# A change to a kernel

A Trainium2 kernel in Tile for eight cores. Each change is traced through the code before it is run; then its result is given, and at the end why.

## The inputs

From the reference program:

~~~python
kernel_name = 'mk_prb_d1_jaxref_r8_9a3f7e'
_drawn_inputs = setup_float32
def setup_float32(seed: int=0):
    np.random.seed(seed)
    _w = jnp.asarray
    def _L0_attn_setup():
        import jax, jax.numpy as jnp
        import numpy as np
        B, S, E, H = (4, 256, 128, 16)
        D = E // H
        def _split_heads(x):
            b, s, _ = x.shape
            return x.reshape(b, s, H, D).transpose(0, 2, 1, 3)
        key = jax.random.key(0)
        ks = jax.random.split(key, 6)
        scale = 1.0 / np.sqrt(E)
        return {'inputs': jax.random.normal(ks[0], (B, S, E), dtype=jnp.float32), 'Wq': jax.random.normal(ks[1], (E, E), dtype=jnp.float32) * scale, 'bq': jnp.zeros((E,), dtype=jnp.float32), 'Wk': jax.random.normal(ks[2], (E, E), dtype=jnp.float32) * scale, 'bk': jnp.zeros((E,), dtype=jnp.float32), 'Wv': jax.random.normal(ks[3], (E, E), dtype=jnp.float32) * scale, 'bv': jnp.zeros((E,), dtype=jnp.float32), 'Wo': jax.random.normal(ks[4], (E, E), dtype=jnp.float32) * scale, 'bo': jnp.zeros((E,), dtype=jnp.float32)}
    _L0_attn_in = _L0_attn_setup()
    def _L0_ffn_setup():
        import jax, jax.numpy as jnp
        import numpy as np
        TOP_K = 2
        key = jax.random.key(0)
        k0, k1, k2, k3, k4 = jax.random.split(key, 5)
        B, S, D, H, E = (4, 256, 128, 256, 8)
        x = jax.random.normal(k0, (B, S, D), dtype=jnp.float32)
        router_w = jax.random.normal(k1, (E, D), dtype=jnp.float32) * D ** (-0.5)
        w_gate = jax.random.normal(k2, (E, D, H), dtype=jnp.float32) * D ** (-0.5)
        w_up = jax.random.normal(k3, (E, D, H), dtype=jnp.float32) * D ** (-0.5)
        w_down = jax.random.normal(k4, (E, H, D), dtype=jnp.float32) * H ** (-0.5)
        return {'x': x, 'router_w': router_w, 'w_gate': w_gate, 'w_up': w_up, 'w_down': w_down}
    _L0_ffn_in = _L0_ffn_setup()
    _d = {'L0_attn_inputs': _L0_attn_in['inputs'], 'L0_attn_Wq': _L0_attn_in['Wq'], 'L0_attn_bq': _L0_attn_in['bq'], 'L0_attn_Wk': _L0_attn_in['Wk'], 'L0_attn_bk': _L0_attn_in['bk'], 'L0_attn_Wv': _L0_attn_in['Wv'], 'L0_attn_bv': _L0_attn_in['bv'], 'L0_attn_Wo': _L0_attn_in['Wo'], 'L0_attn_bo': _L0_attn_in['bo'], 'L0_ffn_router_w': _L0_ffn_in['router_w'], 'L0_ffn_w_gate': _L0_ffn_in['w_gate'], 'L0_ffn_w_up': _L0_ffn_in['w_up'], 'L0_ffn_w_down': _L0_ffn_in['w_down']}
    _x0 = _d['L0_attn_inputs']
    _d['L0_attn_inputs'] = jax.random.normal(jax.random.fold_in(jax.random.key(0), 1), (4, 1024, 128), dtype=_x0.dtype)
    del _x0
    return _d
def setup_float32(seed=0):
    import zlib
    import numpy as np
    out = dict(_drawn_inputs(seed))
    spreads = {'L0_attn_bq': (0.0, 0.8),
     'L0_attn_bk': (0.0, 0.8),
     'L0_attn_bv': (0.0, 0.1),
     'L0_attn_bo': (0.0, 0.1)}
    factors = {}
    for name, (base, spread) in spreads.items():
        noise = np.random.default_rng([zlib.crc32(name.encode()), seed]).standard_normal(out[name].shape)
        drawn = base * np.exp(spread * noise) if base else spread * noise
        out[name] = jnp.asarray(drawn.astype(out[name].dtype))
    for name, factor in factors.items():
        out[name] = (out[name] * factor).astype(out[name].dtype)
    return out
def setup_inputs():
    return {k: jnp.asarray(v).astype(jnp.bfloat16) for k, v in setup_float32(0).items()}
~~~

## The kernel

This version passes the check below.

~~~python
import concourse.bass as bass
from concourse import mybir
from concourse.libnrt import (
    PhysicalAddress,
    get_dma_mask_from_physical,
    logical_to_physical_core_id,
)
F32 = mybir.dt.float32
BF16 = mybir.dt.bfloat16
I32 = mybir.dt.int32
ALU = mybir.AluOpType
ACT = mybir.ActivationFunctionType
AX = mybir.AxisListType
SAFE_SCORE = 70.0
def input_shard_spec():
    return {"L0_attn_inputs": (("core_a", "core_b"), "hbm", None)}
def _constants(nc, cp):
    ident = cp.tile([128, 128], BF16, name="ident")
    nc.gpsimd.memset(ident[:], 1.0)
    nc.gpsimd.affine_select(
        out=ident[:], in_=ident[:], compare_op=ALU.is_equal, fill=0.0,
        base=0, pattern=[[-1, 128]], channel_multiplier=1,
    )
    scr = cp.tile([128, 2], F32, name="scr")
    nc.gpsimd.memset(scr[:], 1e-5)
    vext = cp.tile([128, 8, 16, 9], BF16, name="vext")
    nc.gpsimd.memset(vext[:, :, :, 8:9], 1.0)
    recv = cp.tile([128, 8, 512], BF16, name="recv")
    nc.gpsimd.memset(recv[:, 1:8].bitcast(F32), 0.0)
    xnTo = cp.tile([128, 512], BF16, name="xnTo")
    return ident, scr, vext, recv, xnTo
def kernel(tc, ins, outs):
    nc = tc.nc
    out = outs[0]
    x_in = ins["L0_attn_inputs"]
    Wq, Wk, Wv, Wo = (ins["L0_attn_" + n] for n in ("Wq", "Wk", "Wv", "Wo"))
    bq, bk, bv, bo = (ins["L0_attn_" + n] for n in ("bq", "bk", "bv", "bo"))
    rw, wg, wu, wd = (ins["L0_ffn_" + n] for n in ("router_w", "w_gate", "w_up", "w_down"))
    PE, DVE, POOL, SP, ACTE = (
        mybir.EngineType.PE,
        mybir.EngineType.DVE,
        mybir.EngineType.Pool,
        mybir.EngineType.SP,
        mybir.EngineType.Activation,
    )
    INV = 1.0 / (8.0**0.5)
    with (
        tc.sbuf_pool(name="const", bufs=1) as cp,
        tc.sbuf_pool(name="pp", bufs=6) as ppool,
        tc.sbuf_pool(name="hp", bufs=3) as hpool,
        tc.psum_pool(name="ps", bufs=3) as ps,
        tc.psum_pool(name="pw", bufs=1) as pw,
        tc.psum_pool(name="po", bufs=1) as po,
        tc.manual_schedule(),
        tc.collective(
            replica_groups=[list(range(8))],
            shared_outs=[(consts := _constants(nc, cp))[3][:], consts[4][:]], sems=4,
        ) as cc,
    ):
        ident, scr, vext, recv, xnTo = consts
        xs = cp.tile([128, 4, 128], BF16, name="xs")
        nc.sync.dma_start(out=xs[:], in_=x_in[0].rearrange("(p j) d -> p j d", j=4))
        wqk = cp.tile([128, 2, 128], BF16, name="wqk")
        wg_sb = cp.tile([128, 8, 256], BF16, name="wg_sb")
        nc.sync.dma_start(out=wg_sb[:, 0:2], in_=wg[0:2].rearrange("e d h -> d e h"))
        nc.sync.dma_start(out=wqk[:, 1], in_=Wk[:, :])
        nc.sync.dma_start(out=wqk[:, 0], in_=Wq[:, :])
        bqk = cp.tile([128, 2], BF16, name="bqk")
        nc.scalar.dma_start(out=bqk[:, 0:1], in_=bq[:].unsqueeze(1))
        nc.scalar.dma_start(out=bqk[:, 1:2], in_=bk[:].unsqueeze(1))
        nc.sync.dma_start(out=wg_sb[:, 2:8], in_=wg[2:8].rearrange("e d h -> d e h"))
        wvo = cp.tile([128, 2, 128], BF16, name="wvo")
        nc.sync.dma_start(out=wvo[:, 0], in_=Wv[:, :])
        bvo_bc = cp.tile([128, 2, 128], BF16, name="bvo_bc")
        nc.sync.dma_start(out=bvo_bc[:, 0], in_=bv[:].unsqueeze(0).to_broadcast([128, 128]))
        rw_sb = cp.tile([8, 128], BF16, name="rw_sb")
        nc.sync.dma_start(out=rw_sb[:], in_=rw[:, :])
        wu_sb = cp.tile([128, 8, 256], BF16, name="wu_sb")
        nc.sync.dma_start(out=bvo_bc[:, 1], in_=bo[:].unsqueeze(0).to_broadcast([128, 128]))
        wd_sb = cp.tile([128, 8, 2, 128], BF16, name="wd_sb")
        ones = cp.tile([128, 512], BF16, name="ones")
        nc.vector.memset(ones[:], 1.0)
        bcol = cp.tile([128, 2], F32, name="bcol")
        nc.scalar.activation(scr[:, 0:1], scr[:, 1:2], ACT.Sqrt)
        idv = ident[:].rearrange("p (g s d) -> p s g d", g=4, s=4)
        km = cp.tile([128, 4], F32, name="km")
        nc.vector.tensor_reduce(out=km[:], in_=idv, axis=AX.XY, op=ALU.add)
        kone = cp.tile([128, 5], F32, name="kone")
        nc.vector.tensor_reduce(out=kone[:, 0:4], in_=idv[:, :, :, 0], axis=AX.X, op=ALU.add)
        nc.vector.tensor_copy(out=kone[:, 4:5], in_=kone[:, 0:1])
        qm = cp.tile([128, 4], F32, name="qm")
        nc.vector.tensor_scalar(
            out=qm[:], in0=kone[:, 1:5], scalar1=-1.0, scalar2=1.0, op0=ALU.mult, op1=ALU.add
        )
        blk = cp.tile([128, 16], F32, name="blk")
        nc.vector.tensor_reduce(
            out=blk[:], in_=ident[:].rearrange("p (h d) -> p h d", d=8), axis=AX.X, op=ALU.add
        )
        warm = ps.tile([128, 2, 512], F32, name="warm", tag="s")
        for i in range(64):
            nc.tensor.matmul(warm[:, i % 2, 0:64], lhsT=ones[:, 0:128], rhs=ones[:, 0:64], start=True, stop=True)
        stats = cp.tile([128, 4, 6], F32, name="stats")
        mv = cp.tile([128, 4, 2], F32, name="mv")
        rstd = cp.tile([128, 4], F32, name="rstd")
        std = cp.tile([128, 4], F32, name="std")
        xn = cp.tile([128, 4, 128], BF16, name="xn")
        xnTm = cp.tile([128, 512], BF16, name="xnTm")
        xnT = (xnTm, xnTo)
        def ln_stats(a, b):
            for j in range(a, b):
                nc.vector.bn_stats(out=stats[:, j], in_=xs[:, j])
            for j in range(a, b):
                nc.vector.bn_aggr(out=mv[:, j], in_=stats[:, j])
            nc.scalar.activation(std[:, a:b], mv[:, a:b, 1], ACT.Sqrt, bias=scr[:, 1:2])
        def ln_apply(j):
            nc.vector.tensor_scalar(
                out=xn[:, j], in0=xs[:, j], scalar1=mv[:, j, 0:1], scalar2=rstd[:, j : j + 1],
                op0=ALU.subtract, op1=ALU.mult,
            )
        qc = cp.tile([128, 512], BF16, name="qc")
        kc = cp.tile([128, 2, 512], BF16, name="kc")
        qT = cp.tile([128, 4, 512], BF16, name="qT")
        kT = cp.tile([128, 4, 2, 512], BF16, name="kT")
        sg = cp.tile([128, 16, 512], BF16, name="sg")
        def xtrans(js, pool, tag):
            tp = pool.tile([128, len(js), 128], BF16, name="tp", tag=tag)
            for i, j in enumerate(js):
                nc.tensor.transpose(tp[:, i], xn[:, j], ident[:])
            return tp
        def proj(i, h, pool, tag):
            w = pool.tile([128, 512], F32, name="w", tag=tag)
            nc.tensor.matmul(w[:], lhsT=wqk[:, i], rhs=xnT[h][:], start=True, stop=True)
            return w
        def gate_silu(c0, nc_, t0, nt):
            gp = ps.tile([128, nc_, nt], F32, name="gp", tag="s")
            for c in range(c0, c0 + nc_):
                nc.tensor.matmul(
                    gp[:, c - c0], lhsT=wg_sb[:, c // 2, (c % 2) * 128 : (c % 2 + 1) * 128],
                    rhs=xnTm[:, t0 : t0 + nt], start=True, stop=True,
                )
            nc.scalar.activation(sg[:, c0 : c0 + nc_, t0 : t0 + nt], gp[:], ACT.Silu)
        def kset(s, h):
            nc.gpsimd.tensor_scalar(
                out=kT[:, s, h], in0=kc[:, h], scalar1=km[:, s : s + 1], scalar2=kone[:, s + 1 : s + 2],
                op0=ALU.mult, op1=ALU.add,
            )
        def qset(s):
            nc.gpsimd.tensor_scalar(
                out=qT[:, s], in0=qc[:], scalar1=qm[:, s : s + 1], scalar2=0.0, op0=ALU.mult, op1=ALU.add
            )
        def bias(eng, dst, w, i):
            eng.tensor_scalar(out=dst, in0=w[:], scalar1=1.0, scalar2=bcol[:, i : i + 1], op0=ALU.mult, op1=ALU.add)
        def arms():
            for arm in tc.SwitchCoreId([POOL], n=128):
                base = arm.logical - arm.logical % 8
                yield arm, arm.logical % 8, [
                    logical_to_physical_core_id(base + k, arm.node_id_4) % 128 for k in range(8)
                ]
        def swap():
            for arm, r, phys in arms():
                to = PhysicalAddress.from_phys(phys[r ^ 1], node_id=arm.node_id_4)
                cc.remote_dma(
                    xnTo[:], xnTm[:], remote_sem=cc.sems[3], pid=to.pnc, routing_id=to.rid,
                    dma_engine_mask=get_dma_mask_from_physical(phys[r], phys[r ^ 1]),
                )
                cc.wait_entry_barrier(synchronizes=[recv[:], xnTo[:]])
                cc.wait_inc(
                    cc.sems[3], get_dma_mask_from_physical(phys[r ^ 1], phys[r]).bit_count(), acquire=[xnTo[:]]
                )
        def flat(t):
            return t[:].rearrange("p j t -> p (j t)")
        xmT = cp.tile([128, 4, 128], BF16, name="xmT")
        rwT = cp.tile([128, 8], BF16, name="rwT")
        lgc = cp.tile([128, 5, 8], F32, name="lgc")
        lg = cp.tile([128, 4, 8], F32, name="lg")
        mw = cp.tile([128, 4, 8], F32, name="mw")
        mx8 = cp.tile([128, 4, 8], F32, name="mx8")
        rep = cp.tile([128, 4, 8], F32, name="rep")
        sel = cp.tile([128, 4, 8], F32, name="sel")
        th = cp.tile([128, 4, 8], F32, name="th")
        gs = cp.tile([128, 4], F32, name="gs")
        gate = cp.tile([128, 4, 8], BF16, name="gate")
        am = cp.tile([128, 3], F32, name="am")
        pr = cp.tile([128, 1], F32, name="pr")
        bmax = cp.tile([1, 1], F32, name="bmax")
        okf = cp.tile([1, 1], I32, name="okf")
        def amax(i, src):
            nc.vector.tensor_reduce(
                out=am[:, i : i + 1], in_=src, axis=AX.X, op=ALU.max, apply_absolute_value=True
            )
        def match(j):
            nc.vector.match_replace(out=rep[:, j], in_to_replace=mx8[:, j], in_values=lg[:, j], imm_value=-3.0e38)
        ln_stats(0, 2)
        ln_stats(2, 4)
        nc.scalar.copy(out=bcol[:], in_=bqk[:])
        nc.scalar.activation(scr[:, 0:1], scr[:, 1:2], ACT.Silu)
        nc.vector.reciprocal(rstd[:, 0:2], std[:, 0:2])
        ln_apply(0)
        ln_apply(1)
        nc.vector.reciprocal(rstd[:, 2:4], std[:, 2:4])
        ta = xtrans((0, 1), pw, "w")
        ln_apply(2)
        nc.vector.tensor_copy(out=xnTm[:, 0:256], in_=flat(ta))
        ln_apply(3)
        gate_silu(0, 4, 0, 256)
        tb = xtrans((2, 3), po, "o")
        nc.vector.tensor_copy(out=xnTm[:, 256:512], in_=flat(tb))
        swap()
        gate_silu(0, 4, 256, 256)
        ko = proj(1, 0, po, "o")
        cq = proj(0, 0, pw, "w")
        bias(nc.vector, kc[:, 0], ko, 1)
        bias(nc.vector, qc[:], cq, 0)
        gate_silu(4, 2, 0, 512)
        tr = pw.tile([128, 5, 128], BF16, name="tr", tag="w")
        for j in range(4):
            nc.tensor.transpose(tr[:, j], xs[:, j], ident[:])
        nc.tensor.transpose(tr[:, 4, 0:8], rw_sb[:], ident[0:8, 0:8])
        gate_silu(6, 2, 0, 512)
        nc.scalar.dma_start(out=wu_sb[:], in_=wu[:].rearrange("e d h -> d e h"))
        ko = proj(1, 1, po, "o")
        bias(nc.vector, kc[:, 1], ko, 1)
        nc.vector.tensor_copy(out=xmT[:], in_=tr[:, 0:4])
        nc.vector.tensor_copy(out=rwT[:], in_=tr[:, 4, 0:8])
        gate_silu(8, 2, 0, 512)
        w = pw.tile([128, 5, 8], F32, name="w", tag="w")
        for j in range(4):
            nc.tensor.matmul(w[:, j], lhsT=xmT[:, j], rhs=rwT[:], start=True, stop=True)
        nc.tensor.matmul(w[:, 4], lhsT=ones[:, 0:128], rhs=rwT[:], start=True, stop=True)
        amax(0, qc[:])
        amax(1, kc[:, 0])
        gate_silu(10, 2, 0, 512)
        nc.scalar.dma_start(out=wd_sb[:], in_=wd[:].rearrange("e (c p) d -> p e c d", p=128))
        nc.vector.tensor_copy(out=lgc[:], in_=w[:])
        amax(2, kc[:, 1])
        nc.vector.tensor_tensor(
            out=mw[:], in0=mv[:, :, 0].unsqueeze(2).to_broadcast([128, 4, 8]),
            in1=lgc[:, 4].unsqueeze(1).to_broadcast([128, 4, 8]), op=ALU.mult,
        )
        nc.vector.scalar_tensor_tensor(
            out=pr[:], in0=am[:, 1:2], scalar=am[:, 2:3], in1=am[:, 0:1], op0=ALU.max, op1=ALU.mult
        )
        nc.vector.tensor_tensor(out=lg[:], in0=lgc[:, 0:4], in1=mw[:], op=ALU.subtract)
        gate_silu(12, 2, 0, 512)
        nc.scalar.dma_start(out=wvo[:, 1], in_=Wo[:, :])
        gate_silu(14, 2, 0, 512)
        kset(0, 0)
        for s, h in ((0, -1), (1, 0), (1, -1), (0, 1), (1, 1), (2, 0), (2, 1), (2, -1), (3, 0), (3, 1), (3, -1)):
            qset(s) if h < 0 else kset(s, h)
        bd_ps = po.tile([1, 16], F32, name="bd_ps", tag="o")
        nc.tensor.matmul(bd_ps[:], lhsT=pr[:], rhs=blk[:], start=True, stop=True)
        nc.vector.tensor_tensor(
            out=lg[:], in0=lg[:], in1=rstd[:].unsqueeze(2).to_broadcast([128, 4, 8]), op=ALU.mult
        )
        nc.vector.reduce_max(out=bmax[:], in_=bd_ps[:], axis=AX.X)
        nc.vector.tensor_scalar(out=okf[:], in0=bmax[:], scalar1=SAFE_SCORE / INV, scalar2=None, op0=ALU.is_le)
        def vproj(h):
            w = (po if h else pw).tile([128, 512], F32, name="w", tag="o" if h else "w")
            for j in range(4):
                nc.tensor.matmul(
                    w[:, j * 128 : (j + 1) * 128], lhsT=xnT[h][:, j * 128 : (j + 1) * 128], rhs=wvo[:, 0],
                    start=True, stop=True,
                )
            return w
        def vbias(h, w):
            nc.vector.tensor_tensor(
                out=vext[:, 4 * h : 4 * h + 4, :, 0:8],
                in0=w[:].rearrange("p (b h d) -> p b h d", h=16, d=8),
                in1=bvo_bc[:, 0].rearrange("p (h d) -> p h d", d=8).unsqueeze(1).to_broadcast([128, 4, 16, 8]),
                op=ALU.add,
            )
        gT = cp.tile([8, 512], BF16, name="gT")
        gD = nc.dram_tensor("gD", [8, 512], BF16)
        gB = cp.tile([128, 8, 512], BF16, name="gB")
        xge = cp.tile([128, 8, 512], BF16, name="xge")
        xbo = cp.tile([128, 4, 128], F32, name="xbo")
        def gate_bc():
            w = pw.tile([8, 512], F32, name="w", tag="w")
            for j in range(4):
                nc.tensor.matmul(
                    w[:, j * 128 : (j + 1) * 128], lhsT=gate[:, j], rhs=ident[:], start=True, stop=True
                )
            nc.vector.tensor_copy(out=gT[:], in_=w[:])
            nc.sync.dma_start(out=gD[:], in_=gT[:])
            for e in range(0, 8, 4):
                nc.sync.dma_start(
                    out=gB[:, e : e + 4], in_=gD[e : e + 4].unsqueeze(0).to_broadcast([128, 4, 512])
                )
            nc.gpsimd.tensor_tensor(
                out=xbo[:], in0=xs[:], in1=bvo_bc[:, 1].unsqueeze(1).to_broadcast([128, 4, 128]), op=ALU.add
            )
        def scale_x(e):
            nc.vector.tensor_tensor(out=xge[:, e], in0=gB[:, e], in1=xnTm[:], op=ALU.mult)
        hT = cp.tile([128, 16, 512], BF16, name="hT")
        def up(c):
            w = pw.tile([128, 512], F32, name="w", tag="w")
            nc.tensor.matmul(
                w[:], lhsT=wu_sb[:, c // 2, (c % 2) * 128 : (c % 2 + 1) * 128],
                rhs=xnTm[:] if c < NPLAIN else xge[:, c // 2], start=True, stop=True,
            )
            nc.vector.tensor_tensor(out=hT[:, c], in0=sg[:, c], in1=w[:], op=ALU.mult)
        def scale_h(c):
            nc.gpsimd.tensor_tensor(out=hT[:, c], in0=hT[:, c], in1=gB[:, c // 2], op=ALU.mult)
        res = cp.tile([128, 4, 128], F32, name="res")
        accs = {}
        def down_mm(out, j, c, start, stop):
            nc.tensor.matmul(
                out, lhsT=hT[:, c, j * 128 : (j + 1) * 128], rhs=wd_sb[:, c // 2, c % 2],
                start=start, stop=stop, skip_group_check=True,
            )
        def down(hf, j, c, start=False, stop=False):
            if start:
                accs[hf] = pw.tile([128, 2, 128], F32, name="acc", tag="w")
            down_mm(accs[hf][:, j % 2], j, c, start, stop)
            if stop:
                nc.vector.tensor_tensor(
                    out=res[:, 2 * hf : 2 * hf + 2], in0=accs[hf][:], in1=xbo[:, 2 * hf : 2 * hf + 2], op=ALU.add
                )
        def down_o(c):
            down_mm(o_ps[0][:, 288:416], 0, c, False, False)
        def down_o_end():
            nc.vector.tensor_tensor(out=xbo[:, 0], in0=o_ps[0][:, 288:416], in1=xbo[:, 0], op=ALU.add)
        nc.scalar.activation(scr[:, 0:1], scr[:, 1:2], ACT.Exp)
        nc.scalar.activation(th[:], lg[:], ACT.Tanh, scale=0.5)
        NPLAIN = 4
        vw = [vproj(0), vproj(1)]
        pieces = [(slice(0, 2), slice(0, 128)), (slice(2, 4), slice(0, 64)), (slice(2, 4), slice(64, 128))]
        sizes = [256, 128, 128]
        quads = [(p, s, i) for p, n in enumerate(sizes) for s in range(4) for i in range(n // 64)]
        NQ = len(quads)
        last = {p: max(k for k, t in enumerate(quads) if t[0] == p) for p in range(3)}
        o_ps = {}
        outb = cp.tile([128, 4, 128], BF16, name="outb")
        at = cp.tile([128, 4, 16, 8], BF16, name="at")
        atT = cp.tile([128, 4, 128], BF16, name="atT")
        def scores(k, st=None):
            p, s, i = quads[k]
            n = sizes[p]
            tiles, rows = pieces[p]
            st = st or [ps.tile([128, 2, 512], F32, name="st", tag="s") for _ in range(2)]
            m = 512 // n
            for b in range(m):
                kb = m * i + b
                for g in range(4):
                    nc.tensor.matmul(
                        st[g // 2][:, g % 2, b * n : (b + 1) * n].rearrange("p (j r) -> p j r", j=2),
                        lhsT=kT[32 * g : 32 * g + 32, s, kb // 4, (kb % 4) * 128 : (kb % 4 + 1) * 128],
                        rhs=qT[32 * g : 32 * g + 32, s].rearrange("p (j r) -> p j r", j=4)[:, tiles, rows],
                        start=True, stop=True,
                    )
            return st
        nxt = scores(0)
        ok = nc.values_load(okf[0:1, 0:1], engines=[PE, DVE], min_val=0, max_val=1)
        with tc.If(ok == 0, preferred_fallthrough_block=False):
            for j in range(4):
                nm = hpool.tile([128, 4, 4, 32], BF16, name="nm")
                nc.vector.memset(nm[:], 0.0)
                for h in range(16):
                    g, s = divmod(h, 4)
                    r = 8 * ((s + 1) % 4)
                    sc = ps.tile([128, 2, 512], F32, name="sc", tag="s")
                    for kk in range(2):
                        nc.tensor.matmul(
                            sc[:, kk],
                            lhsT=qT[32 * g : 32 * g + 32, s, j * 128 : (j + 1) * 128],
                            rhs=kT[32 * g : 32 * g + 32, s, kk],
                            start=True, stop=True,
                        )
                    nc.vector.tensor_reduce(
                        out=nm[:, s, g, r : r + 1], in_=sc[:], axis=AX.XY, op=ALU.max, negate=True,
                    )
                nt = ps.tile([128, 4, 128], BF16, name="nt", tag="s")
                for s in range(4):
                    nc.tensor.transpose(nt[:, s], nm[:, s].rearrange("p g c -> p (g c)"), ident[:])
                nc.vector.tensor_tensor(
                    out=qT[:, :, j * 128 : (j + 1) * 128], in0=qT[:, :, j * 128 : (j + 1) * 128],
                    in1=nt[:], op=ALU.add,
                )
            scores(0, nxt)
        def pvmul(k, pts):
            p, s, i = quads[k]
            n = sizes[p]
            m = 512 // n
            nj, j0 = n // 128, (0, 2, 3)[p]
            fresh = p not in o_ps
            if fresh:
                o_ps[p] = po.tile([128, 512], F32, name="o_ps", tag="o")
            o4 = o_ps[p][:, 0 : 144 * nj].rearrange("p (j h d) -> p j h d", j=nj, h=16)
            for g in range(4):
                h = 4 * g + s
                for b in range(m):
                    for j in range(nj):
                        nc.tensor.matmul(
                            o4[:, j, h],
                            lhsT=pts[g // 2][:, g % 2, b * n + j * 128 : b * n + (j + 1) * 128],
                            rhs=vext[:, m * i + b, h],
                            start=fresh, stop=(k == last[p] and g == 3 and b == m - 1 and j == nj - 1),
                            skip_group_check=True,
                        )
                        fresh = False
            if i == n // 64 - 1:
                o = o4.rearrange("p j (g s) d -> p j g s d", s=4)[:, :, :, s]
                a = at[:, j0 : j0 + nj].rearrange("p j (g s) d -> p j g s d", s=4)[:, :, :, s]
                rl = hpool.tile([128, nj, 4, 1], F32, name="rl")
                nc.vector.reciprocal(rl[:], o[:, :, :, 8:9])
                nc.vector.tensor_tensor(
                    out=a, in0=o[:, :, :, 0:8], in1=rl[:].to_broadcast([128, nj, 4, 8]), op=ALU.mult
                )
        def attr(p):
            j0, nj = (0, 2, 3)[p], sizes[p] // 128
            atp = pw.tile([128, nj, 128], BF16, name="atp", tag="w")
            for j in range(nj):
                nc.tensor.transpose(atp[:, j], at[:, j0 + j].rearrange("p h d -> p (h d)"), ident[:])
            nc.vector.tensor_copy(out=atT[:, j0 : j0 + nj], in_=atp[:])
        def finish(p):
            tiles, rows = pieces[p]
            q0, n = (0, 256, 384)[p], sizes[p] // 2
            aT = atT[:].rearrange("p j t -> p (j t)")
            w = pw.tile([128, 2, 128], F32, name="w", tag="w")
            for j in range(2):
                nc.tensor.matmul(
                    w[rows, j], lhsT=aT[:, q0 + j * n : q0 + (j + 1) * n], rhs=wvo[:, 1], start=True, stop=True
                )
            nc.vector.tensor_tensor(out=outb[rows, tiles], in0=w[rows], in1=res[rows, tiles], op=ALU.add)
        ov = out[:].rearrange("b (h p j) d -> p (b h) (j d)", h=2, p=128, j=4)
        def gather(p):
            tiles, rows = pieces[p]
            cols = slice(tiles.start * 128, tiles.stop * 128)
            mine = outb[:].rearrange("p j d -> p (j d)")[rows, cols]
            nc.sync.dma_start(out=ov[rows, 0, cols], in_=mine)
            for arm, r, phys in arms():
                masks = [get_dma_mask_from_physical(phys[k], phys[0]) for k in range(8)]
                if r == 0:
                    cc.wait_inc(
                        cc.sems[p], sum(m.bit_count() for m in masks[1:]), acquire=[recv[rows, :, cols]]
                    )
                else:
                    to = PhysicalAddress.from_phys(phys[0], node_id=arm.node_id_4)
                    cc.remote_dma(
                        recv[rows, r, cols], mine,
                        remote_sem=cc.sems[p], pid=to.pnc, routing_id=to.rid, dma_engine_mask=masks[r],
                    )
            nc.sync.dma_start(out=ov[rows, 1:8, cols], in_=recv[rows, 1:8, cols])
        def gates():
            for j in range(4):
                nc.vector.max(out=mx8[:, j], in_=lg[:, j])
            vbias(0, vw[0])
            nc.vector.memset(mx8[:, :, 2:8], 3.0e38)
            for j in range(4):
                match(j)
            nc.vector.tensor_scalar(out=th[:], in0=th[:], scalar1=1.0, scalar2=0.5, op0=ALU.add, op1=ALU.mult)
            nc.vector.tensor_tensor(out=sel[:], in0=rep[:], in1=lg[:], op=ALU.not_equal)
            vbias(1, vw[1])
            nc.vector.tensor_tensor(out=th[:], in0=th[:], in1=sel[:], op=ALU.mult)
            nc.vector.reduce_sum(out=gs[:], in_=th[:], axis=AX.X)
            nc.vector.tensor_scalar_add(gs[:], gs[:], 1e-10)
            nc.vector.reciprocal(gs[:], gs[:])
            nc.vector.tensor_tensor(
                out=gate[:], in0=th[:], in1=gs[:].unsqueeze(2).to_broadcast([128, 4, 8]), op=ALU.mult
            )
        late = {
            1: [(gate_bc,)],
            2: [(up, 0)],
            3: [(up, 1)],
            4: [(up, 2)],
            5: [(up, 3)] + [(scale_x, e) for e in range(2, 5)],
            6: [(scale_h, c) for c in range(4)] + [(scale_x, e) for e in range(5, 8)],
        }
        ups = [(up, c) for c in range(NPLAIN, 16)]
        ahead = {9: (4, 5), 10: (6, 0), 11: (7, 1), 13: (2, 3, 8), 14: (9, 10), 15: (11,)}
        side = []
        for hf in range(2):
            units = [(j, c) for c in range(16) for j in (2 * hf, 2 * hf + 1) if j or c > 11]
            side += ["late"] + [(down, hf, j, c, i == 0, i == len(units) - 1) for i, (j, c) in enumerate(units)]
            if hf == 0:
                side += ["next", "late", (attr, 0), "next", "late", (finish, 0), (gather, 0), "next"]
            else:
                side += ["next", "late", (attr, 1), "next", "late", (finish, 1), (gather, 1)]
        def run(items, budget, late=True):
            while items and budget > 0:
                it = items[0]
                if it == "late" and not late:
                    return
                items.pop(0)
                if it == "next":
                    return
                if type(it) is tuple:
                    it[0](*it[1:])
                    budget -= it[0] is down
        gates()
        prev = None
        for k in range(NQ):
            sts, pts = nxt, []
            for st in sts:
                pt = ppool.tile([128, 2, 512], BF16, name="pt")
                nc.scalar.activation(pt[:], st[:], ACT.Exp, scale=INV)
                pts.append(pt)
            if prev is not None:
                pvmul(*prev)
                if prev[0] == last[0]:
                    down_o_end()
            prev = (k, pts)
            for c in ahead.get(k, ()):
                down_o(c)
            if not ups:
                run(side, 2, late=False)
            if k + 1 < NQ:
                nxt = scores(k + 1)
            for f, *a in late.get(k, []):
                f(*a)
            if k > NPLAIN + 1:
                if ups:
                    f, c = ups.pop(0)
                    f(c)
                else:
                    run(side, 4)
        assert not side
        pvmul(*prev)
        attr(2)
        finish(2)
        gather(2)
~~~

## The check

Each version is built for the chip and then run in the instruction-level simulator with its race detector on. The run must end, and the outputs must be finite and agree with the reference within bounds. A version can fail by a data race, a semaphore race, a deadlock, NaN or inf, wrong values, a read of memory that it has not written, or a refusal by the build. The simulator fills memory that was never written with NaN and refuses most reads of bytes that still belong to an earlier tile. Tile gives a tile its slot at its first write; tiles of one tag take their slots in the order in which the code first writes them, while other ready work may be reordered; a deadlock over slots is found when the kernel is built.

## Change 1, to the kernel above

~~~diff
--- before.py
+++ after.py
@@ -46,9 +46,9 @@
     INV = 1.0 / (8.0**0.5)
     with (
         tc.sbuf_pool(name="const", bufs=1) as cp,
-        tc.sbuf_pool(name="pp", bufs=6) as ppool,
+        tc.sbuf_pool(name="pp", bufs=5) as ppool,
         tc.sbuf_pool(name="hp", bufs=3) as hpool,
-        tc.psum_pool(name="ps", bufs=3) as ps,
+        tc.psum_pool(name="ps", bufs=2) as ps,
         tc.psum_pool(name="pw", bufs=1) as pw,
         tc.psum_pool(name="po", bufs=1) as po,
         tc.manual_schedule(),
@@ -208,29 +208,28 @@
         swap()
         gate_silu(0, 4, 256, 256)
         ko = proj(1, 0, po, "o")
+        gate_silu(4, 3, 0, 512)
         cq = proj(0, 0, pw, "w")
         bias(nc.vector, kc[:, 0], ko, 1)
         bias(nc.vector, qc[:], cq, 0)
-        gate_silu(4, 2, 0, 512)
+        gate_silu(7, 3, 0, 512)
+        nc.scalar.dma_start(out=wu_sb[:], in_=wu[:].rearrange("e d h -> d e h"))
+        ko = proj(1, 1, po, "o")
         tr = pw.tile([128, 5, 128], BF16, name="tr", tag="w")
         for j in range(4):
             nc.tensor.transpose(tr[:, j], xs[:, j], ident[:])
         nc.tensor.transpose(tr[:, 4, 0:8], rw_sb[:], ident[0:8, 0:8])
-        gate_silu(6, 2, 0, 512)
-        nc.scalar.dma_start(out=wu_sb[:], in_=wu[:].rearrange("e d h -> d e h"))
-        ko = proj(1, 1, po, "o")
+        gate_silu(10, 3, 0, 512)
+        nc.scalar.dma_start(out=wd_sb[:], in_=wd[:].rearrange("e (c p) d -> p e c d", p=128))
         bias(nc.vector, kc[:, 1], ko, 1)
         nc.vector.tensor_copy(out=xmT[:], in_=tr[:, 0:4])
         nc.vector.tensor_copy(out=rwT[:], in_=tr[:, 4, 0:8])
-        gate_silu(8, 2, 0, 512)
         w = pw.tile([128, 5, 8], F32, name="w", tag="w")
         for j in range(4):
             nc.tensor.matmul(w[:, j], lhsT=xmT[:, j], rhs=rwT[:], start=True, stop=True)
         nc.tensor.matmul(w[:, 4], lhsT=ones[:, 0:128], rhs=rwT[:], start=True, stop=True)
         amax(0, qc[:])
         amax(1, kc[:, 0])
-        gate_silu(10, 2, 0, 512)
-        nc.scalar.dma_start(out=wd_sb[:], in_=wd[:].rearrange("e (c p) d -> p e c d", p=128))
         nc.vector.tensor_copy(out=lgc[:], in_=w[:])
         amax(2, kc[:, 1])
         nc.vector.tensor_tensor(
@@ -241,9 +240,8 @@
             out=pr[:], in0=am[:, 1:2], scalar=am[:, 2:3], in1=am[:, 0:1], op0=ALU.max, op1=ALU.mult
         )
         nc.vector.tensor_tensor(out=lg[:], in0=lgc[:, 0:4], in1=mw[:], op=ALU.subtract)
-        gate_silu(12, 2, 0, 512)
         nc.scalar.dma_start(out=wvo[:, 1], in_=Wo[:, :])
-        gate_silu(14, 2, 0, 512)
+        gate_silu(13, 3, 0, 512)
         kset(0, 0)
         for s, h in ((0, -1), (1, 0), (1, -1), (0, 1), (1, 1), (2, 0), (2, 1), (2, -1), (3, 0), (3, 1), (3, -1)):
             qset(s) if h < 0 else kset(s, h)
@@ -326,30 +324,32 @@
         vw = [vproj(0), vproj(1)]
         pieces = [(slice(0, 2), slice(0, 128)), (slice(2, 4), slice(0, 64)), (slice(2, 4), slice(64, 128))]
         sizes = [256, 128, 128]
-        quads = [(p, s, i) for p, n in enumerate(sizes) for s in range(4) for i in range(n // 64)]
-        NQ = len(quads)
-        last = {p: max(k for k, t in enumerate(quads) if t[0] == p) for p in range(3)}
+        banks = [
+            (p, s, i, g) for p, n in enumerate(sizes) for s in range(4) for i in range(n // 64) for g in range(4)
+        ]
+        steps = [banks[i : i + 3] for i in range(0, len(banks), 3)]
+        NS = len(steps)
         o_ps = {}
         outb = cp.tile([128, 4, 128], BF16, name="outb")
         at = cp.tile([128, 4, 16, 8], BF16, name="at")
         atT = cp.tile([128, 4, 128], BF16, name="atT")
         def scores(k, st=None):
-            p, s, i = quads[k]
-            n = sizes[p]
-            tiles, rows = pieces[p]
-            st = st or [ps.tile([128, 2, 512], F32, name="st", tag="s") for _ in range(2)]
-            m = 512 // n
-            for b in range(m):
-                kb = m * i + b
-                for g in range(4):
-                    nc.tensor.matmul(
-                        st[g // 2][:, g % 2, b * n : (b + 1) * n].rearrange("p (j r) -> p j r", j=2),
-                        lhsT=kT[32 * g : 32 * g + 32, s, kb // 4, (kb % 4) * 128 : (kb % 4 + 1) * 128],
-                        rhs=qT[32 * g : 32 * g + 32, s].rearrange("p (j r) -> p j r", j=4)[:, tiles, rows],
-                        start=True, stop=True,
-                    )
+            st = st or ps.tile([128, 3, 512], F32, name="st", tag="s")
+            todo = []
+            for u, (p, s, i, g) in enumerate(steps[k]):
+                n = sizes[p]
+                tiles, rows = pieces[p]
+                for b in range(512 // n):
+                    kb = 512 // n * i + b
+                    todo.append((b / (512 // n), u, (
+                        st[:, u, b * n : (b + 1) * n].rearrange("p (j r) -> p j r", j=2),
+                        kT[32 * g : 32 * g + 32, s, kb // 4, (kb % 4) * 128 : (kb % 4 + 1) * 128],
+                        qT[32 * g : 32 * g + 32, s].rearrange("p (j r) -> p j r", j=4)[:, tiles, rows],
+                    )))
+            for _, _, (o, l, r) in sorted(todo, key=lambda t: t[:2]):
+                nc.tensor.matmul(o, lhsT=l, rhs=r, start=True, stop=True)
             return st
-        nxt = scores(0)
+        ahead_st = [scores(0), scores(1)]
         ok = nc.values_load(okf[0:1, 0:1], engines=[PE, DVE], min_val=0, max_val=1)
         with tc.If(ok == 0, preferred_fallthrough_block=False):
             for j in range(4):
@@ -358,7 +358,7 @@
                 for h in range(16):
                     g, s = divmod(h, 4)
                     r = 8 * ((s + 1) % 4)
-                    sc = ps.tile([128, 2, 512], F32, name="sc", tag="s")
+                    sc = ahead_st[h % 2]
                     for kk in range(2):
                         nc.tensor.matmul(
                             sc[:, kk],
@@ -367,18 +367,19 @@
                             start=True, stop=True,
                         )
                     nc.vector.tensor_reduce(
-                        out=nm[:, s, g, r : r + 1], in_=sc[:], axis=AX.XY, op=ALU.max, negate=True,
+                        out=nm[:, s, g, r : r + 1], in_=sc[:, 0:2], axis=AX.XY, op=ALU.max, negate=True,
                     )
-                nt = ps.tile([128, 4, 128], BF16, name="nt", tag="s")
+                nt = ahead_st[0][:, 2].bitcast(BF16)[:, 0:512].rearrange("p (s t) -> p s t", s=4)
                 for s in range(4):
                     nc.tensor.transpose(nt[:, s], nm[:, s].rearrange("p g c -> p (g c)"), ident[:])
                 nc.vector.tensor_tensor(
                     out=qT[:, :, j * 128 : (j + 1) * 128], in0=qT[:, :, j * 128 : (j + 1) * 128],
-                    in1=nt[:], op=ALU.add,
-                )
-            scores(0, nxt)
-        def pvmul(k, pts):
-            p, s, i = quads[k]
+                    in1=nt, op=ALU.add,
+                )
+            for k, st in enumerate(ahead_st):
+                scores(k, st)
+        def pvmul(bank, pt):
+            p, s, i, g = bank
             n = sizes[p]
             m = 512 // n
             nj, j0 = n // 128, (0, 2, 3)[p]
@@ -386,19 +387,19 @@
             if fresh:
                 o_ps[p] = po.tile([128, 512], F32, name="o_ps", tag="o")
             o4 = o_ps[p][:, 0 : 144 * nj].rearrange("p (j h d) -> p j h d", j=nj, h=16)
-            for g in range(4):
-                h = 4 * g + s
-                for b in range(m):
-                    for j in range(nj):
-                        nc.tensor.matmul(
-                            o4[:, j, h],
-                            lhsT=pts[g // 2][:, g % 2, b * n + j * 128 : b * n + (j + 1) * 128],
-                            rhs=vext[:, m * i + b, h],
-                            start=fresh, stop=(k == last[p] and g == 3 and b == m - 1 and j == nj - 1),
-                            skip_group_check=True,
-                        )
-                        fresh = False
-            if i == n // 64 - 1:
+            h = 4 * g + s
+            full = i == n // 64 - 1 and g == 3
+            for b in range(m):
+                for j in range(nj):
+                    nc.tensor.matmul(
+                        o4[:, j, h],
+                        lhsT=pt[:, b * n + j * 128 : b * n + (j + 1) * 128],
+                        rhs=vext[:, m * i + b, h],
+                        start=fresh, stop=(full and s == 3 and b == m - 1 and j == nj - 1),
+                        skip_group_check=True,
+                    )
+                    fresh = False
+            if full:
                 o = o4.rearrange("p j (g s) d -> p j g s d", s=4)[:, :, :, s]
                 a = at[:, j0 : j0 + nj].rearrange("p j (g s) d -> p j g s d", s=4)[:, :, :, s]
                 rl = hpool.tile([128, nj, 4, 1], F32, name="rl")
@@ -406,6 +407,8 @@
                 nc.vector.tensor_tensor(
                     out=a, in0=o[:, :, :, 0:8], in1=rl[:].to_broadcast([128, nj, 4, 8]), op=ALU.mult
                 )
+                if p == 0 and s == 3:
+                    down_o_end()
         def attr(p):
             j0, nj = (0, 2, 3)[p], sizes[p] // 128
             atp = pw.tile([128, nj, 128], BF16, name="atp", tag="w")
@@ -459,63 +462,57 @@
                 out=gate[:], in0=th[:], in1=gs[:].unsqueeze(2).to_broadcast([128, 4, 8]), op=ALU.mult
             )
         late = {
-            1: [(gate_bc,)],
-            2: [(up, 0)],
-            3: [(up, 1)],
-            4: [(up, 2)],
-            5: [(up, 3)] + [(scale_x, e) for e in range(2, 5)],
-            6: [(scale_h, c) for c in range(4)] + [(scale_x, e) for e in range(5, 8)],
+            2: [(gate_bc,)],
+            3: [(up, 0)],
+            4: [(up, 1)],
+            5: [(up, 2)],
+            6: [(up, 3)],
+            7: [(scale_x, e) for e in range(2, 5)],
+            8: [(scale_h, c) for c in range(4)] + [(scale_x, e) for e in range(5, 8)],
         }
         ups = [(up, c) for c in range(NPLAIN, 16)]
-        ahead = {9: (4, 5), 10: (6, 0), 11: (7, 1), 13: (2, 3, 8), 14: (9, 10), 15: (11,)}
+        ahead = {9 + i: c for i, c in enumerate((4, 5, 6, 7, 8, 9, 10, 11, 0, 1, 2, 3))}
         side = []
         for hf in range(2):
             units = [(j, c) for c in range(16) for j in (2 * hf, 2 * hf + 1) if j or c > 11]
-            side += ["late"] + [(down, hf, j, c, i == 0, i == len(units) - 1) for i, (j, c) in enumerate(units)]
-            if hf == 0:
-                side += ["next", "late", (attr, 0), "next", "late", (finish, 0), (gather, 0), "next"]
-            else:
-                side += ["next", "late", (attr, 1), "next", "late", (finish, 1), (gather, 1)]
-        def run(items, budget, late=True):
+            side += [(down, hf, j, c, i == 0, i == len(units) - 1) for i, (j, c) in enumerate(units)]
+            side += ["next", (attr, hf), "next", (finish, hf), (gather, hf), "next"]
+        def run(items, budget):
             while items and budget > 0:
-                it = items[0]
-                if it == "late" and not late:
-                    return
-                items.pop(0)
+                it = items.pop(0)
                 if it == "next":
                     return
-                if type(it) is tuple:
-                    it[0](*it[1:])
-                    budget -= it[0] is down
+                it[0](*it[1:])
+                budget -= it[0] is down
         gates()
-        prev = None
-        for k in range(NQ):
-            sts, pts = nxt, []
-            for st in sts:
-                pt = ppool.tile([128, 2, 512], BF16, name="pt")
-                nc.scalar.activation(pt[:], st[:], ACT.Exp, scale=INV)
-                pts.append(pt)
-            if prev is not None:
-                pvmul(*prev)
-                if prev[0] == last[0]:
-                    down_o_end()
-            prev = (k, pts)
-            for c in ahead.get(k, ()):
-                down_o(c)
-            if not ups:
-                run(side, 2, late=False)
-            if k + 1 < NQ:
-                nxt = scores(k + 1)
+        todo = []
+        for k in range(NS):
+            st, n = ahead_st[k], len(steps[k])
+            pt = ppool.tile([128, 3, 512], BF16, name="pt")
+            nc.scalar.activation(pt[:, 0:n], st[:, 0:n], ACT.Exp, scale=INV)
+            if 1 <= k < NS - 1:
+                ahead_st.append(scores(k + 1))
+            for i, (bank, *a) in enumerate(todo):
+                if i and bank[0] != todo[i - 1][0][0]:
+                    todo = todo[i:]
+                    break
+                pvmul(bank, *a)
+            else:
+                todo = []
+            todo += [(bank, pt[:, i]) for i, bank in enumerate(steps[k])]
+            if k in ahead:
+                down_o(ahead[k])
             for f, *a in late.get(k, []):
                 f(*a)
-            if k > NPLAIN + 1:
+            if k > 7:
                 if ups:
                     f, c = ups.pop(0)
                     f(c)
                 else:
                     run(side, 4)
         assert not side
-        pvmul(*prev)
+        for bank, pt in todo:
+            pvmul(bank, pt)
         attr(2)
         finish(2)
         gather(2)
~~~

### Trace

1. The diff, in order.
- Pools: `pp` goes from 6 to 5 slots, `ps` from 3 to 2.
- Gate phase: the `gate_silu` chunks become (0,4) twice, then (4,3), (7,3), (10,3), (13,3). `proj(1,1)` moves ahead of `tr`, and the `wu_sb` and `wd_sb` DMAs shift.
- `quads` becomes `banks` grouped by three into `steps`. `scores` fills one [128,3,512] tile, and two are made before the loop.
- `If` body: it allocates no PSUM and reuses `ahead_st`, with `nt` as a bitcast view; both score tiles are rewritten at the end.
- `pvmul` works per bank, and `down_o_end` moves into it.
- `late`, `ahead`, `side` and `run` are rescheduled, and the main loop is rewritten around `todo`.

2. Space. A `ps` slot is now three 2 KiB banks; two slots give 6, plus `pw` 1 and `po` 1, which is 8, exactly the PSUM banks of a partition. `pp` goes from 6×2048 = 12288 to 5×3072 = 15360 bytes, a growth of 3 KiB. The large constants (`sg`, `hT` 16 KiB each; `recv`, `kT`, `gB`, `xge` 8 KiB each) put the whole near 110 KiB, far below the limit. Closed.

3. Gate chunks. Ranges 0–3, 4–6, 7–9, 10–12, 13–15 cover all 16. With nt=512 each `gp[:, c - c0]` is one bank, and with (4,256) two chunks fill a bank. The Silu reads 1536 fp32 elements, under ScalarE's PSUM free-size limit. Slots alternate between the two `s` slots, each released by the Silu.

4. Do the moved projections close a slot cycle? On tag `w` the order is `ta`, `cq`, `tr`, `w`, `vproj(0)`; on `o` it is `tb`, `ko`, `ko`, `bd_ps`, `vproj(1)`. The second `ko` needs `bias(nc.vector, kc[:, 0], ko, 1)`, which stands earlier on VectorE. `tr` needs the `qc` bias, also earlier. `proj(1,1)` makes TensorE wait for `xnTo`, whose sender needs `xnTm`, written before `swap()`. Nothing needed by the swap sits behind that matmul, on this core or its peer. Closed.

5. Bank list: 64 for p=0, 32 for p=1, 32 for p=2, total 128. Thus `NS` = 43; step 42 has two banks. Step 0 is (0,0,0,g0..2); step 1 is (0,0,0,3),(0,0,1,0),(0,0,1,1). Step 21 is bank 63 of p=0 and 64, 65 of p=1. Step 32 starts exactly at 96, so p=1 to p=2 needs no split.

6. Can two row tiles meet in one bank? `lhsT=kT[32 * g : ...]` puts each g on its own row tile, and different row tiles writing one bank is what the Trainium skill's PSUM page calls a collision. In `scores`, bank `u` holds one (p,s,i,g), so all its matmuls share one row tile. On slot reuse the Exp read lies between. The sort key `(b/m, u)` is unique, so it only interleaves banks. For p=0, b*n is 0 or 256; for p=1, 0,128,256,384; each fills 512 columns. Closed on the main path.

7. The `If` body is different: `scores(0)` wrote st0 bank 1 with g=1, and h=0, kk=1 writes it with g=0; no reader stands between them. Is this a collision? Six matmuls of `scores(1)` and the branch lie between, but no wait on the earlier matmul's completion is printed. It matters only when `ok == 0`. The bound sums max|q|·max|k| over 8 channels and compares with 70·2.828 = 198. LayerNormed inputs with weights scaled by 1/sqrt(128) give unit spread, so maxima near 3.3 plus a bias near 0.64 give about 4; 8·16 is about 126, and the largest head perhaps 160. The branch is most likely skipped on all cores. Within the body, later reuses have `tensor_reduce` between them, and the transposes and the `qT` update precede the final rewrites. A small residual remains.

8. Legality of the `nt` view: one bank of 512 fp32 bitcast to 1024 bf16, of which 512 become [128,4,128]. Transposes write bf16 from bf16 `nm`, with even contiguous runs of 128; VectorE reads it as its only PSUM input. `sc[:, 0:2]` matches the two written banks. Closed.

9. Main loop slots. k=0: Exp of st0, no append. k=1: Exp of st1, then `scores(2)` takes st0's slot, freed by Exp 0. In general `scores(k+1)` waits for Exp k-1, and Exp k waits for scores k, issued earlier. k=41 appends scores 42; k=42 appends none. No cycle. At k=42 only `pt[:, 0:2]` is written, and only i=0,1 are put in `todo`.

10. `todo`. k=1 does step 0. At k=22 bank 63 runs, then the p change breaks, leaving two banks; `todo += ...` appends step 22. At k=23 five p=1 banks run. Live `pt` tiles then are 21, 22, 23: three of five slots. The tail runs banks 126 and 127 before `attr(2)`.

11. `o_ps` flags. Only the first matmul of each p has `start=fresh` true; it clears the bank's bits, so later columns overwrite first and accumulate after, as the PSUM page states. `down_o` uses columns 288:416, outside 0:288, and runs at k=9..20 after that start at k=1. `full` is g=3 at the last i, when all four g of that s are accumulated. `o_ps[1]` is first written at k=23, after the reciprocal, multiply and `down_o_end` of k=22 release the only `po` slot. `o_ps[2]` follows at k=33, after k=32 reads `o_ps[1]`.

12. Is `hT[c]` ready for `down_o`? `up(0..3)` run at k=3..6, and `scale_h` at k=8. `up(4+i)` runs at k=8+i, the last at k=19. `down_o(4)` at k=9 follows `up(4)` at k=8; `down_o(11)` at k=16 follows k=15; chunks 0–3 come at k=17..20. `xge` 2–4 is ready at k=7, 5–7 at k=8. `gate_bc` at k=2 follows both `vbias` calls. All writers precede.

13. `side`. hf=0 has 4+16 = 20 units, four per trip at k=20..24. The stop add at k=24 reads `xbo[:, 0]`, which `down_o_end` updates at k=22: right order. j=0 gets c 0–11 by `down_o`, 12–15 by `down`, each once. `attr(0)` is at k=26, finish and gather at k=27. hf=1 has 32 units at k=28..35, `attr(1)` at k=37, after p=1 completed at k=32; finish and gather are at k=38. `side` is empty before 42, so the assert holds. `acc` holds `pw` with no other `w` tile between. In `acc`, j=0's first write finds its bits cleared by the j=1 start, so it overwrites.

14. Names: removed `quads`, `NQ`, `last`, `prev` have no remaining use; `todo` in `scores` is local; loop-level `n`, `st`, `a` are shadowed in the helpers. The gather semaphores and their order 0, 1, 2 are unchanged, and no Pool compute follows the first gather.

15. Weighing. The riskiest new access is the unread score tile overwritten by another row tile in the `If`, met only on a branch that the estimate in step 7 leaves untaken. The riskiest one always executed is `xbo[:, 0]`, closed by `if p == 0 and s == 3: down_o_end()` at k=22 before the stop at k=24. The forecast is a pass.

Verdict before the run: it passes the check (chance of passing: 88 in 100).

### Result

The version passed the check.

## Why change 1 passed

A near version deadlocked:

~~~text
concourse.bass_interp.DeadlockException: Deadlock detected!
Tile sc_665 (needed by I-666, InstMatmult from kernel.py::363) is waiting for a slot of tag 's' of pool 'ps' (bufs=2); all of that tag's slots are held by st_637, st_644.
If the tiles on a line above must be live at the same time, raise bufs= for their tag or give some of them another tag.
Core 0, ins I-667, InstMatmult from kernel.py::363 deadlocked waiting for instruction I-666, InstMatmult from kernel.py::363 to start in instruction I-667
Core 0, ins I-668, InstTensorReduce from kernel.py::369 deadlocked waiting for instruction I-667, InstMatmult from kernel.py::363 to complete in instruction I-668
[cut]
~~~

From that version to this one:

~~~diff
--- before.py
+++ after.py
@@ -359,5 +359,5 @@
                     g, s = divmod(h, 4)
                     r = 8 * ((s + 1) % 4)
-                    sc = ps.tile([128, 2, 512], F32, name="sc", tag="s")
+                    sc = ahead_st[h % 2]
                     for kk in range(2):
                         nc.tensor.matmul(
@@ -368,12 +368,12 @@
                         )
                     nc.vector.tensor_reduce(
-                        out=nm[:, s, g, r : r + 1], in_=sc[:], axis=AX.XY, op=ALU.max, negate=True,
+                        out=nm[:, s, g, r : r + 1], in_=sc[:, 0:2], axis=AX.XY, op=ALU.max, negate=True,
                     )
-                nt = ps.tile([128, 4, 128], BF16, name="nt", tag="s")
+                nt = ahead_st[0][:, 2].bitcast(BF16)[:, 0:512].rearrange("p (s t) -> p s t", s=4)
                 for s in range(4):
                     nc.tensor.transpose(nt[:, s], nm[:, s].rearrange("p g c -> p (g c)"), ident[:])
                 nc.vector.tensor_tensor(
                     out=qT[:, :, j * 128 : (j + 1) * 128], in0=qT[:, :, j * 128 : (j + 1) * 128],
-                    in1=nt[:], op=ALU.add,
+                    in1=nt, op=ALU.add,
                 )
             for k, st in enumerate(ahead_st):
~~~

The riskiest place is the fallback under `tc.If(ok == 0, ...)`. With `bufs=2` on pool `ps`, `ahead_st = [scores(0), scores(1)]` has already written both slots of tag `s`, and both tiles are read after the branch: the first two trips run Exp on `ahead_st[k]`. A tile keeps its slot until its last access, so no third `s` tile can be written inside the body.

The near version tried that. Its message reads "Tile sc_665 ... is waiting for a slot of tag 's' of pool 'ps' (bufs=2); all of that tag's slots are held by st_637, st_644". Those two are the prefetched score tiles, and their release lies behind the very body that waits.

This version allocates no `s` tile there: `sc = ahead_st[h % 2]` and `nt = ahead_st[0][:, 2].bitcast(BF16)...` borrow the held tiles, `sc[:, 0:2]` reduces only the two banks rewritten, and `for k, st in enumerate(ahead_st): scores(k, st)` restores both from the updated `qT` before Exp. The kernel before the change could allocate `sc` because it had three slots and only two held.

The deciding rule, slots granted at first write and kept to the last use, comes from the check's text and the message. Whether this input takes the branch is not printed.

The trace in hindsight. The forecast was right. Steps 2, 9 and 1 carried it: eight PSUM banks exactly, main-loop slots free in order, and step 1's remark that the body "allocates no PSUM". That remark was never turned into the slot argument, so the risk the near version shows was closed only implicitly; steps 7 and 8 examined the borrowed tiles for collisions and legality instead. Step 7's six matmuls of `scores(1)` are counted rightly: the three banks (0,0,0,3), (0,0,1,0), (0,0,1,1) have `512 // n` = 2 blocks each. Two figures are false, and neither changes a conclusion: in step 7, 8·16 is 128, not about 126, and in step 2 the printed tiles and pools add up to about 120 KiB per partition, not near 110. Step 7 also names only one of two such banks: `scores(1)` wrote bank 0 of the second tile with g=3, and h=1, kk=0 writes it with g=0, again with no reader between. Step 7's 126 to 160 bound was an estimate, and its row-tile doubt on a chip stays open, not run.

To carry over. When a change cuts a tag's `bufs` and prefetched tiles of it are held across a conditional block, count the slots still owed a later read before accepting any tile of that tag first written inside the block, even one rarely executed.
